# A change to a kernel

A Trainium2 kernel in raw Bass. Each change is traced through the code before it is run; then its result is given, and at the end why.

## The inputs

From the reference program:

~~~python
kernel_name = 'mk_xattn_ffn_d1_seqx_r4_0a30d2'
~~~

The reference program's inputs, by name, type and shape:

~~~text
x: float32 [128, 128, 256]
ctx_1024: float32 [128, 128, 256]
L0_xattn_wq: float32 [256, 256]
L0_xattn_wk: float32 [256, 256]
L0_xattn_wv: float32 [256, 256]
L0_xattn_wo: float32 [256, 256]
L0_ffn_W_in: float32 [256, 1024]
L0_ffn_b_in: float32 [1024]
L0_ffn_W_out: float32 [1024, 256]
L0_ffn_b_out: float32 [256]
~~~

## The kernel

This version passes the check below. Parts that the changes do not touch are left out, as marked.

~~~python
from contextlib import ExitStack
import concourse.bass as bass
from concourse import mybir
ALU = mybir.AluOpType
ACT = mybir.ActivationFunctionType
F32 = mybir.dt.float32
F16 = mybir.dt.float16
I16 = mybir.dt.int16
I32 = mybir.dt.int32
U32 = mybir.dt.uint32
AX_X = mybir.AxisListType.X
AX_XY = mybir.AxisListType.XY
RMAX = bass.bass_isa.ReduceOp.max
P = 128
HD = 16
NH = P // HD
NF = P // 2
KTOP = 4
UNROLL = 8
PEELED = 8
LAST = 5
INT16 = 32767.0
INT8 = 127.0
TINY = 1e-8
EPS = 1e-5
OUT_AFTER = (2, 4, 6, 7)
C_DFT = 0
C_INV = C_DFT + P
C_ID = C_INV
C_MASK = C_ID + P
C_IOTA = C_MASK + P
C_LOW = C_IOTA + HD
C_KEEP = C_LOW + 1
C_ALL = C_KEEP + 3
W_UP = 64.0
Q_DOWN = 2.0 ** -22
G_UP = P / 2.0
CORR_UP = W_UP * W_UP * Q_DOWN * G_UP
# ... lines 39 to 42 left out
    table = np.zeros((P, C_ALL), np.float64)
# ... lines 44 to 58 left out
    table[:, C_ID:C_ID + P] = np.eye(P)
    table[:, C_MASK:C_MASK + P] = (t[:, None] % NH) == (t[None, :] % NH)
    table[:, C_IOTA:C_IOTA + HD] = np.arange(HD)
    table[:, C_LOW] = t // NH + P
    keep = (t % NF != 0).astype(np.float64)
    table[:, C_KEEP] = keep * Q_DOWN
    table[:, C_KEEP + 1] = -keep * Q_DOWN
    table[:, C_KEEP + 2] = (1 - keep) * Q_DOWN
    return table.astype(np.float32), inv16
def xattn_ffn_kernel(nc, x, ctx_in, ctx_turned, wq, wk, wv, wo, w_in, b_in, w_out, b_out, table, inv_table, out, x1_dram):
    B, L, D = x.shape
    FF = w_in.shape[0]
    DC = D // P
    FC = FF // P
    PAIRS = B // 2
    QUADS = B // 4
    assert L == P and DC == 2 and (PAIRS - PEELED) % UNROLL == 0 and QUADS % 2 == 0
    x_v = x.rearrange("(n b) l d -> n l b d", b=2)
    c_v = ctx_in.rearrange("(n b) l d -> n l b d", b=2)
# ... lines 78 to 80 left out
    with ExitStack() as ctx:
        def sb(name, shape, dt):
            return ctx.enter_context(nc.sbuf_tensor(name, shape, dt))
        def sem(name):
            return ctx.enter_context(nc.semaphore(name))
# ... lines 86 to 103 left out
        hmax = sb("hmax", [P, QUADS, FC], F32)
# ... lines 105 to 108 left out
        wout_rel = sb("wout_rel", [P, FC], F32)
        z_scale = sb("z_scale", [P, FC], F32)
        one = sb("one", [P, 12], F32)
        x_amax, x_up, h_amax, h_up, y_scale, wo_top, wo_topr, wo_part, xm_part, hm_part = [
            one[:, n:n + 1] for n in range(10)]
        ARENA = 14700
        arena = sb("arena", [P, ARENA], F32)
        at = [0]
        def cut(n, words, shape):
            a = at[0]
            at[0] += n * words
            assert at[0] <= ARENA
            return [arena[:, a + k * words:a + (k + 1) * words].rearrange(shape[0], **shape[1]) for k in range(n)]
        PAIR = ("p (b d) -> p b d", dict(b=2))
        FOUR = ("p (c b l) -> p c b l", dict(c=2, b=2))
# ... lines 124 to 129 left out
        HALVES = ("p (s k) -> p s k", dict(s=2))
# ... lines 131 to 140 left out
        SMALL = ("p (g k) -> p g k", dict(g=4))
# ... lines 142 to 161 left out
        half = cut(1, 2, ("p (b d) -> p b d", dict(b=2)))[0]
        raw = xnt[:, :, :, :, :].rearrange("p n c b l -> p (n c b l)")[:, PAIRS * 512 - 10240:PAIRS * 512]
        w_in_raw = raw[:, 0:2048].rearrange("p (c d) -> p c d", c=FC)
        w_out_raw = raw[:, 2048:4096].rearrange("p (c n) -> p c n", c=FC)
        w_in_i = raw[:, 4096:5120].bitcast(I16).rearrange("p (c d) -> p c d", c=FC)
        w_out_i = raw[:, 5120:6144].bitcast(I16).rearrange("p (c d) -> p c d", c=FC)
        w_in_qt = raw[:, 6144:8192].rearrange("p (c d) -> p c d", c=FC)
        w_attn_raw = raw[:, 8192:10240].rearrange("p (w c n) -> p w c n", w=4, c=DC)
        at = [0]
        xi = cut(1, 512, ("p (k) -> p k", {}))[0].bitcast(I16).rearrange("p (c n t) -> p c n t", c=2, n=2)
        hid = cut(4, 512, ("p (k) -> p k", {}))
        hq = [v.bitcast(I16) for v in cut(2, 256, ("p (k) -> p k", {}))]
        gbuf = [v.bitcast(F16).rearrange("p (s f t) -> p s f t", s=2, f=FC)
                for v in cut(2, FC * 512, ("p (k) -> p k", {}))]
        yq = cut(1, 2048, ("p (m b d) -> p m b d", dict(m=2, b=4)))[0]
        bank = [ctx.enter_context(nc.psum_tensor(f"bank{n}", [P, 512], F32)) for n in range(8)]
        four = lambda n: bank[n][:, :].rearrange("p (c b l) -> p c b l", c=2, b=2)
        freq = lambda n: bank[n][:, :].rearrange("p (c r b f) -> p c r b f", c=2, r=2, b=2)
        pair = lambda n: bank[n][:, :].rearrange("p (b d) -> p b d", b=2)
        names = """const_in direct_in weights_in w_in_loaded ffn_in w_in_rounded w_in_back w_in_ready
            half_ready p1 p2 rstd1 rstd2 ln1 ln1_stats ln2_stats front_cf front_fx
            cf_out fx_out v_done k_done q_done vt_out q_out q_patched terms_done sums_done inv_done
            sc_top hd_done top_done shift_done exp_done w16_done wrep_done mt_done mt_out ot_done
            ot_out ot_low fx_low cf_low sum_high cs_ready ct_high ct_ready w_high w_split y_done x1_done xn1_done xnt_done xnt_out xmax_part x_chain w_chain ln_chain
            wo_chain sc_chain xmax_all xmax_done x_scale wtop_all xi_done xhi_done xlo_done b_mm
            b_gelu b_max hmax_part hmax_all h_scale c_mm c_gelu c_hq c_hi c_lo c_y c_x1b
            c_out""".split()
        S = {n: sem("s_" + n) for n in names}
        s_x_in = [sem(f"s_x_in{n}") for n in range(UNROLL)]
        s_t_in = sem("s_t_in")
        s_c_in = [sem(f"s_c_in{n}") for n in range(2)]
        s_x1_st = sem("s_x1_st")
        s_x1_ld = [sem(f"s_x1_ld{n}") for n in range(2)]
        s_out = [sem(f"s_out{n}") for n in range(2)]
        def wait(eng, s, n):
            if isinstance(n, int) and n <= 0:
                return
            eng.wait_ge(s, n)
        def upto(n):
            return min(n, PAIRS) if isinstance(n, int) else n
        s_passed = sem("s_passed")
        def wait_apart(eng, s, n):
            eng.wait_ge(s, n)
            if not isinstance(n, int):
                eng.sem_inc(s_passed, 1)
        def steps(eng, step, last=LAST):
            for t in range(PEELED):
                step(t, t % UNROLL)
            with eng.Fori(PEELED // UNROLL, PAIRS // UNROLL) as j:
                for k in range(UNROLL):
                    step(j * UNROLL + k, k)
            for t in range(PAIRS, PAIRS + last):
                step(t, t % UNROLL)
        def active(t, lagged):
            if isinstance(t, int):
                return 0 <= t - lagged < PAIRS
            return True
        def landed(t, n):
            return 16 * (t // 2 + 1) if isinstance(t, int) else (t - n % 2) * 8 + 16
        block = ctx.enter_context(nc.Block())
        @block.sync
        def _(sp):
            sp.dma_start(w_in_raw, w_in.rearrange("(c p) d -> p c d", p=P)).then_inc(S["w_in_loaded"], 16)
            sp.dma_start(cst[:, :], table).then_inc(S["const_in"], 16)
            sp.dma_start(w_out_raw, w_out.rearrange("(c p) n -> p c n", p=P)).then_inc(S["ffn_in"], 16)
            def rows(v, p):
                if isinstance(p, int):
                    return v[p]
                names = "abcde"[:len(v.shape) - 1]
                return v[(bass.ds(p, 1),) + (slice(None),) * (len(v.shape) - 1)].rearrange(
                    f"n {' '.join(names)} -> (n {names[0]}) {' '.join(names[1:])}")
            def load_x(t, n):
                wait(sp, S["x1_done"], t - (UNROLL - 1))
                sp.dma_start(xin[n], rows(x_v, t)).then_inc(s_x_in[n], 16)
            def load_context(t, n):
                wait(sp, S["front_cf"], t - 1)
                sp.dma_start(cin[n % 2], rows(c_v, t)).then_inc(s_c_in[n % 2], 16)
            def load_turned(p):
                wait(sp, S["ct_ready"], p)
                sp.dma_start(cturn, rows(ctx_turned, p)).then_inc(s_t_in, 16)
            load_x(0, 0)
            load_context(0, 0)
            for n, w in enumerate((wq, wv, wo, wk)):
                sp.dma_start(w_attn_raw[:, n, :, :], w.rearrange("(c p) n -> p c n", p=P)).then_inc(S["weights_in"], 16)
            sp.dma_start(inv16[:, :, :, :], inv_table).then_inc(S["direct_in"], 16)
            load_x(1, 1)
            load_context(1, 1)
            sp.dma_start(b_in_sb[:, :], b_in.rearrange("(c p) -> p c", p=P), allow_slow_non_contiguous=True).then_inc(S["ffn_in"], 16)
            sp.dma_start(b_out_sb[:, :], b_out.rearrange("(a n) -> a n", a=1).broadcast_to([P, D])).then_inc(S["ffn_in"], 16)
            def step(t, n):
                if active(t, 0) and not (isinstance(t, int) and t < 2):
                    load_x(t, n)
                if active(t, 1) and not (isinstance(t, int) and t < 3):
                    load_context(t - 1, n - 1)
                if active(t, LAST + 1):
                    p = t - (LAST + 1)
                    wait(sp, S["x1_done"], p + 1)
                    sp.dma_start(rows(x1_v, p), x1).then_inc(s_x1_st, 16)
                if active(t, 2):
                    load_turned(t - 2)
            steps(sp, step, LAST + 1)
            sp.wait_ge(s_x1_st, 16 * PAIRS)
            sp.wait_ge(S["rstd2"], PAIRS)
            sp.wait_ge(S["xnt_out"], PAIRS)
            def load_x1(q, m):
                wait(sp, s_out[m], 16 * ((q - m) // 2) if isinstance(q, int) else (q - m) * 8)
                sp.dma_start(yq[:, m, :, :], rows(x1_q, q)).then_inc(s_x1_ld[m], 16)
            def store(q, m):
                wait(sp, S["c_out"], q + 1)
                sp.dma_start(rows(out_q, q), yq[:, m, :, :]).then_inc(s_out[m], 16)
            load_x1(0, 0)
            load_x1(1, 1)
            with sp.Fori(0, QUADS // 2 - 1) as i:
                for m in range(2):
                    store(i * 2 + m, m)
                    load_x1(i * 2 + (m + 2), m)
            store(QUADS - 2, 0)
            store(QUADS - 1, 1)
            for m in range(2):
                sp.wait_ge(s_out[m], 16 * (QUADS // 2))
        @block.tensor
        def _(pe):
            pe.wait_ge(S["const_in"], 16)
            pe.wait_ge(S["w_in_rounded"], 1)
# ... lines 286 to 292 left out
            PARTS = ((0, 0), (1, 0), (0, 1))
            def dft_context(p, n):
                m = n % 2
                wait(pe, s_c_in[m], landed(p, n))
                wait(pe, S["cf_low"], p)
                for c in range(DC):
                    for b in range(2):
                        last = nc.tensor.matmul(freq(1)[:, c, :, b, :], cin[m][:, b, c * P:(c + 1) * P], dft, start=True, stop=True)
                last.then_inc(S["front_cf"], 1)
            def dft_norm(p, n):
                m = n % 2
                wait(pe, S["ln1"], p + 1)
                wait(pe, S["fx_low"], p)
                for c in range(DC):
                    for b in range(2):
                        last = nc.tensor.matmul(freq(2)[:, c, :, b, :], xn[:, b, c * P:(c + 1) * P], dft, start=True, stop=True)
                last.then_inc(S["front_fx"], 1)
            def project_k(p):
                wait(pe, S["cf_low"], p + 1)
                wait(pe, S["terms_done"], p)
                for r in range(2):
                    for c in range(DC):
                        for n, (i, j) in enumerate(PARTS):
                            last = nc.tensor.matmul(bank[3][:, r * D:(r + 1) * D], cf16[:, i, c, r, :], w16[:, j, 3, c, :],
                                                    start=c == 0 and n == 0, stop=c == DC - 1 and n == 2)
                last.then_inc(S["k_done"], 1)
# ... lines 319 to 336 left out
            def mixing(p):
                wait(pe, S["wrep_done"], p + 1)
                wait(pe, S["x1_done"], p)
                for c in range(DC):
                    for b in range(2):
                        last = nc.tensor.transpose(four(0)[:, c, b, :], wrep[:, 2 * c + b, :, :].rearrange("p r h -> p (r h)"), ident)
                last.then_inc(S["mt_done"], 1)
            def turn_ln2(p, n):
                wait(pe, S["xn1_done"], p + 1)
                wait(pe, S["ot_out"], upto(p + 2))
                for c in range(DC):
                    for b in range(2):
                        last = nc.tensor.transpose(four(7)[:, c, b, :], xn1[:, b, c * P:(c + 1) * P], ident)
                last.then_inc(S["xnt_done"], 1)
            def attend(p, n):
                wait(pe, S["mt_out"], p + 1)
                wait(pe, S["vt_out"], p + 1)
                wait(pe, S["xnt_out"], p - 1)
                for c in range(DC):
                    for b in range(2):
                        last = nc.tensor.matmul(four(7)[:, c, b, :], vt[n % 2][:, c, b, :], mt[:, c, b, :], start=True, stop=True)
                last.then_inc(S["ot_done"], 1)
# ... lines 359 to 397 left out
            steps(pe, step)
            pe.wait_ge(S["top_done"], PAIRS)
            pe.wait_ge(S["x1_done"], PAIRS)
            pe.wait_ge(S["xnt_out"], PAIRS)
            def hidden(q, f, b):
                for s in range(2):
                    for c in range(DC):
                        rhs = xq[:, bass.ds(q, 1), s, c, :].rearrange("p q t -> p (q t)")
                        last = nc.tensor.matmul(bank[b][:, :], win16[:, c, f * P:(f + 1) * P], rhs,
                                                start=s == 0 and c == 0, stop=s == 1 and c == DC - 1)
                return last
            with pe.Fori(0, QUADS) as q:
                pe.wait_ge(S["xlo_done"], q + 1)
                for f in range(FC):
                    pe.wait_ge(S["b_gelu"], q * FC + (f + 1))
                    hidden(q, f, f).then_inc(S["b_mm"], 1)
            pe.wait_ge(S["b_gelu"], (QUADS + 1) * FC)
            def output(q, m, tchunk):
                wait(pe, S["c_out"], q)
                for f in range(FC):
                    wait(pe, S["c_lo"], q * FC + (f + 1))
                    for s in range(2):
                        last = nc.tensor.matmul(bank[4 + tchunk][:, 0:D], gbuf[m][:, s, f, tchunk * P:(tchunk + 1) * P],
                                                wout16[:, f, :], start=f == 0 and s == 0, stop=f == FC - 1 and s == 1)
                last.then_inc(S["c_y"], 1)
            def quad(q, m, has_hidden, has_output):
                for f in range(FC):
                    if has_hidden:
                        wait(pe, S["c_gelu"], q * FC + (f - 3))
                        hidden(q, f, f % 4).then_inc(S["c_mm"], 1)
                    if has_output and f in OUT_AFTER:
                        output(q - 1, 1 - m, OUT_AFTER.index(f))
            quad(0, 0, True, False)
            quad(1, 1, True, True)
            with pe.Fori(1, QUADS // 2) as i:
                quad(i * 2, 0, True, True)
                quad(i * 2 + 1, 1, True, True)
            quad(QUADS, 0, False, True)
        @block.scalar
        def _(act):
            def copy(dst, src, done):
                nc.scalar.activation(dst, src, ACT.Copy).then_inc(S[done], 1)
            act.wait_ge(S["weights_in"], 64)
            nc.scalar.activation(w16[:, 0], w_attn_raw, ACT.Copy, scale=W_UP).then_inc(S["w_high"], 1)
            for f in range(FC // 2):
                act.wait_ge(S["w_in_back"], f + 1)
                last = nc.scalar.activation(win16[:, :, f * P:(f + 1) * P], bank[f][:, 0:D].rearrange("p (c e) -> p c e", c=DC), ACT.Copy)
            last.then_inc(S["w_in_ready"], 1)
            act.wait_ge(S["w_in_ready"], 2)
            def normalize(dst, src, rs, nm, done):
                for b in range(2):
                    last = nc.scalar.activation(dst[:, b, :], src[:, b, :], ACT.Identity, bias=nm[:, b, :], scale=rs[:, b, :])
                last.then_inc(S[done], 1)
            def step(t, n):
                if active(t, 3):
                    p, m = t - 3, (n - 3) % 2
                    act.wait_ge(S["shift_done"], p + 1)
                    wait(act, S["w16_done"], p - 1)
                    nc.scalar.activation(ex[m], shift, ACT.Exp, scale=1.0 / CORR_UP).then_inc(S["exp_done"], 1)
                if active(t, 1):
                    p = t - 1
# ... lines 459 to 469 left out
                if active(t, 3):
                    p, m = t - 3, (n - 3) % 2
                    act.wait_ge(S["v_done"], p + 1)
                    wait(act, S["ot_done"], p - 1)
                    nc.scalar.activation(vt[m].rearrange("p c b l -> p (c b l)"), bank[6][:, :], ACT.Copy, scale=1.0 / W_UP).then_inc(S["vt_out"], 1)
                if active(t, 2):
                    p, m = t - 2, n % 2
# ... lines 477 to 479 left out
                if active(t, 1):
# ... lines 481 to 484 left out
                    nc.scalar.activation(qs[:, 1, :], bank[4][:, D:2 * D], ACT.Copy, scale=keep)
                    nc.scalar.activation(qs[:, 2, :], bank[4][:, 0:D], ACT.Copy, scale=minus_keep).then_inc(S["q_out"], 1)
                if active(t, 5):
                    p, m = t - 5, (n - 5) % 2
                    act.wait_ge(S["rstd2"], p + 1)
                    wait(act, S["xmax_part"], p)
                    wait(act, S["xnt_done"], p)
# ... lines 492 to 510 left out
                    act.wait_ge(S["xnt_done"], p + 1)
                    dst = xnt[:, p, :, :, :] if isinstance(p, int) else xnt[:, bass.ds(p, 1), :, :, :].rearrange("p n c b l -> p (n c) b l")
                    copy(dst, four(7), "xnt_out")
            steps(act, step)
            act.wait_ge(S["x_scale"], 1)
            def gelu(dst, b, f, done):
                nc.scalar.activation(dst, bank[b][:, :], ACT.Gelu, bias=b_in_sb[:, f:f + 1],
                                     scale=z_scale[:, f:f + 1]).then_inc(S[done], 1)
            act.nop().then_inc(S["b_gelu"], FC)
            def first(q):
                for f in range(FC):
                    act.wait_ge(S["b_mm"], q * FC + (f + 1))
                    act.wait_ge(S["b_max"], q * FC + (f + 1))
                    gelu(hid[f % 4], f, f, "b_gelu")
            first(0)
            with act.Fori(1, QUADS) as q:
                first(q)
            act.wait_ge(S["h_scale"], 1)
            def quad(q):
                for f in range(FC):
                    act.wait_ge(S["c_mm"], q * FC + (f + 1))
                    wait(act, S["c_hq"], q * FC + (f - 3))
                    gelu(hid[f % 4], f % 4, f, "c_gelu")
            quad(0)
            with act.Fori(1, QUADS) as q:
                quad(q)
        @block.gpsimd
        def _(pool):
            pool.wait_ge(S["wo_chain"], 1)
            nc.gpsimd.partition_all_reduce(wo_top, wo_part, P, RMAX).then_inc(S["wtop_all"], 1)
            pool.wait_ge(S["w_in_ready"], 2)
            nc.gpsimd.memset(half, -0.5).then_inc(S["half_ready"], 1)
            pool.wait_ge(S["half_ready"], 1)
            def rstd(p, m, mv, rs, nm, stats, chain, taken, done):
                pool.wait_ge(S[stats], p + 1)
                wait_apart(pool, S[stats], p + 1)
                if not isinstance(p, int) or p > 1:
                    wait_apart(pool, S[taken], p - 1)
                nc.gpsimd.tensor_scalar(nm[m], mv[m][:, :, 0:1], -1.0, None, ALU.mult)
                nc.gpsimd.tensor_scalar(rs[m], mv[m][:, :, 1:2], EPS, None, ALU.add).then_inc(S[chain], 1)
                pool.wait_ge(S[chain], p * 2 + 1)
                nc.gpsimd.tensor_tensor(rs[m], rs[m], half, ALU.pow).then_inc(S[chain], 1)
                pool.wait_ge(S[chain], p * 2 + 2)
                nc.gpsimd.tensor_tensor(nm[m], nm[m], rs[m], ALU.mult).then_inc(S[done], 1)
            def step(t, n):
                if active(t, 2):
                    p = t - 2
                    pool.wait_ge(S["terms_done"], p + 1)
                    wait(pool, S["cs_ready"], p)
                    nc.gpsimd.tensor_tensor(csum, prod[:, :, 0, :], prod[:, :, 1, :], ALU.add).then_inc(S["sums_done"], 1)
                if active(t, 2):
                    p = t - 2
                    pool.wait_ge(S["sum_high"], p + 1)
                    nc.gpsimd.tensor_tensor(cs16[:, 1], csum, cs16[:, 0], ALU.subtract).then_inc(S["cs_ready"], 1)
                if active(t, 5):
                    rstd(t - 5, (n - 5) % 2, mv2, rs2, nm2, "ln2_stats", "p2", "xn1_done", "rstd2")
                if active(t, 0):
                    rstd(t, n % 2, mv1, rs1, nm1, "ln1_stats", "p1", "ln1", "rstd1")
                if active(t, 4):
                    pool.wait_ge(S["ot_out"], t - 4 + 1)
                    nc.gpsimd.tensor_tensor(ot16[:, 1], ot32, ot16[:, 0], ALU.subtract).then_inc(S["ot_low"], 1)
                if active(t, 2):
                    p, m = t - 2, n % 2
                    pool.wait_ge(S["ct_high"], p + 1)
                    nc.gpsimd.tensor_tensor(ct16[:, 1], cturn, ct16[:, 0], ALU.subtract).then_inc(S["ct_ready"], 1)
            steps(pool, step)
            pool.wait_ge(S["sc_chain"], 1)
            nc.gpsimd.partition_all_reduce(x_amax, xm_part, P, RMAX).then_inc(S["xmax_all"], 1)
            pool.wait_ge(S["hmax_part"], 1)
            nc.gpsimd.partition_all_reduce(h_amax, hm_part, P, RMAX).then_inc(S["hmax_all"], 1)
            def bias(q, m):
                wait(pool, s_x1_ld[m], 16 * ((q - m) // 2 + 1) if isinstance(q, int) else (q - m) * 8 + 16)
                nc.gpsimd.tensor_tensor(yq[:, m, :, :], yq[:, m, :, :], b_out_sb[:, :].unsqueeze(1).broadcast_to([P, 4, D]),
                                        ALU.add).then_inc(S["c_x1b"], 1)
            with pool.Fori(0, QUADS // 2) as i:
                bias(i * 2, 0)
                bias(i * 2 + 1, 1)
        @block.vector
        def _(dve):
            V = nc.vector
            chain = [0]
            def link(ins):
                chain[0] += 1
                ins.then_inc(S["w_chain"], 1)
                dve.wait_ge(S["w_chain"], chain[0])
            def round_rows(raw, top_, up, ints):
                link(V.tensor_reduce(top_[:, :], raw, AX_X, ALU.max, apply_absolute_value=True))
                link(V.tensor_scalar(top_[:, :], top_[:, :], TINY, None, ALU.max))
                link(V.reciprocal(up[:, :], top_[:, :]))
                link(V.tensor_scalar(up[:, :], up[:, :], INT8, None, ALU.mult))
                link(V.tensor_tensor(ints, raw, up[:, :].unsqueeze(2).broadcast_to([P, FC, D]), ALU.mult))
# ... lines 602 to 605 left out
            flat = lambda v: v.rearrange("p w c n -> p (w c n)")
            V.scalar_tensor_tensor(flat(w16[:, 1]), flat(w_attn_raw), W_UP, flat(w16[:, 0]), ALU.mult, ALU.subtract).then_inc(S["w_split"], 1)
            dve.wait_ge(S["ffn_in"], 48)
            round_rows(w_out_raw, wout_max, wout_up, w_out_i)
            V.tensor_copy(wout16[:, :, :], w_out_i)
            V.tensor_reduce(wo_part, wout_max[:, :], AX_X, ALU.max).then_inc(S["wo_chain"], 1)
            for f in range(FC // 2, FC):
                dve.wait_ge(S["w_in_back"], f + 1)
# ... lines 614 to 619 left out
            def statistics1(t, n):
                wait(dve, s_x_in[n], 16 * (t // UNROLL + 1) if isinstance(t, int) else (t - n) * (16 // UNROLL) + 16)
                wait(dve, S["ln1_stats"], t)
                for b in range(2):
                    last = V.bn_stats(st1[:, b, :], xin[n][:, b, :])
                last.then_inc(S["ln_chain"], 1)
            def moments1(t, n):
                m = n % 2
                wait_apart(dve, S["ln_chain"], t + 1)
                if not isinstance(t, int) or t > 1:
                    wait_apart(dve, S["rstd1"], t - 1)
                for b in range(2):
                    last = V.bn_aggr(mv1[m][:, b, :], st1[:, b, :])
                last.then_inc(S["ln1_stats"], 1)
            def spread(p, n):
                m = n % 2
                dve.wait_ge(S["hd_done"], p + 1)
                V.tensor_tensor(hot, cst[:, C_IOTA:C_IOTA + HD].unsqueeze(1).unsqueeze(3).broadcast_to([P, 4, HD, KTOP]),
                                head_dim_i.unsqueeze(2).broadcast_to([P, 4, HD, KTOP]), ALU.is_equal).then_inc(S["w_chain"], 1)
                dve.wait_ge(S["exp_done"], p + 1)
                V.tensor_reduce(ssum[:, :, 0:1], ex[m], AX_X, ALU.add).then_inc(S["w_chain"], 1)
            def select(p, n):
                m = n % 2
                dve.wait_ge(S["w_chain"], p * 5 + (base + 1))
                V.tensor_tensor(hot, hot, ex[m].unsqueeze(2).broadcast_to([P, 4, HD, KTOP]), ALU.mult).then_inc(S["w_chain"], 1)
                dve.wait_ge(S["w_chain"], p * 5 + (base + 2))
                V.reciprocal(rsum[:, :, 0:1], ssum[:, :, 0:1]).then_inc(S["w_chain"], 1)
                dve.wait_ge(S["w_chain"], p * 5 + (base + 3))
                wait(dve, S["wrep_done"], p)
                V.tensor_reduce(wmix, hot, AX_X, ALU.add).then_inc(S["w_chain"], 1)
            def weigh(p):
                dve.wait_ge(S["w_chain"], p * 5 + (base + 5))
                V.tensor_tensor(wmix, wmix, rsum[:, :, 0:1].broadcast_to([P, 4, HD]), ALU.mult).then_inc(S["w16_done"], 1)
            def mix_out(p):
                dve.wait_ge(S["mt_done"], p + 1)
                wait(dve, S["ot_done"], p)
                V.tensor_tensor(mt.rearrange("p c b l -> p (c b) l"), four(0).rearrange("p c b l -> p (c b) l"),
                                mask.unsqueeze(1).broadcast_to([P, 4, P]), ALU.mult).then_inc(S["mt_out"], 1)
            def take_low(dst, src, high, ready, done, p):
                dve.wait_ge(S[ready], p + 1)
                V.tensor_tensor(dst, src, high, ALU.subtract).then_inc(S[done], 1)
            def patch_q(p):
                dve.wait_ge(S["q_out"], p + 1)
                V.scalar_tensor_tensor(qs[:, 2, :], bank[4][:, D:2 * D], drop, qs[:, 2, :], ALU.mult, ALU.add).then_inc(S["q_patched"], 1)
            def products(p):
                dve.wait_ge(S["k_done"], p + 1)
                wait(dve, S["cs_ready"], p)
                ps = bank[3][:, :].rearrange("p (r e) -> p r e", r=2)
                V.tensor_tensor(prod[:, 0, :, :], qs[:, 0:2, :], ps, ALU.mult)
                dve.wait_ge(S["q_patched"], p + 1)
                V.tensor_tensor(prod[:, 1, :, :], qs[:, 1:3, :], ps, ALU.mult).then_inc(S["terms_done"], 1)
            def residual(p, n):
                dve.wait_ge(S["y_done"], p + 1)
                wait(dve, s_x1_st, p * 16)
                wait(dve, S["xn1_done"], p)
                V.scalar_tensor_tensor(x1, pair(0), 1.0 / W_UP, xin[n], ALU.mult, ALU.add).then_inc(S["x1_done"], 1)
            def statistics2(p):
                dve.wait_ge(S["x1_done"], p + 1)
                wait(dve, S["ln2_stats"], p)
                for b in range(2):
                    last = V.bn_stats(st2[:, b, :], x1[:, b, :])
                last.then_inc(S["x_chain"], 1)
            def moments2(p, n):
                m = n % 2
                wait_apart(dve, S["x_chain"], p + 1)
                if not isinstance(p, int) or p > 1:
                    wait_apart(dve, S["rstd2"], p - 1)
                for b in range(2):
                    last = V.bn_aggr(mv2[m][:, b, :], st2[:, b, :])
                last.then_inc(S["ln2_stats"], 1)
            def magnitude(p, n):
                wait_apart(dve, S["xn1_done"], p + 1)
                V.tensor_reduce(xmax[:, bass.ds(p, 1)], xn1, AX_XY, ALU.max, apply_absolute_value=True).then_inc(S["xmax_part"], 1)
            def top_values(p, n):
                m = n % 2
                wait_apart(dve, S["inv_done"], p + 1)
                for g in range(4):
                    last = V.max(top[m][:, g, :], four(5)[:, g // 2, g % 2, :])
                last.then_inc(S["sc_top"], 1)
            def top_places(p, n):
                m = n % 2
                dve.wait_ge(S["sc_top"], p * 2 + 1)
                wait(dve, S["exp_done"], p)
                V.tensor_tensor(shift, top[m][:, :, 0:KTOP], top[m][:, :, 0:1].broadcast_to([P, 4, KTOP]), ALU.subtract).then_inc(S["shift_done"], 1)
                for g in range(4):
                    last = V.max_index(lag[m][:, g, :], top[m][:, g, :], four(5)[:, g // 2, g % 2, :])
                last.then_inc(S["top_done"], 1)
            def negate_lags(p, n):
                m = n % 2
                dve.wait_ge(S["top_done"], p + 1)
                V.scalar_tensor_tensor(head_dim_i, lag[m][:, :, 0:KTOP], -1.0, low.unsqueeze(1).broadcast_to([P, 4, KTOP]),
                                       ALU.mult, ALU.add).then_inc(S["sc_top"], 1)
            def head_lags(p):
                dve.wait_ge(S["sc_top"], p * 2 + 2)
                V.tensor_scalar(head_dim_i, head_dim_i, HD - 1, None, ALU.bitwise_and).then_inc(S["hd_done"], 1)
            base = chain[0]
            def step(t, n):
                if active(t, 1):
                    take_low(cf16[:, 1].rearrange("p c r k -> p (c r k)"), bank[1][:, :],
                             cf16[:, 0].rearrange("p c r k -> p (c r k)"), "cf_out", "cf_low", t - 1)
                if active(t, 5):
                    residual(t - 5, (n - 5) % UNROLL)
                if active(t, 3):
                    head_lags(t - 3)
                if active(t, 1):
                    take_low(fx16[:, 1].rearrange("p c r k -> p (c r k)"), bank[2][:, :],
                             fx16[:, 0].rearrange("p c r k -> p (c r k)"), "fx_out", "fx_low", t - 1)
                if active(t, 5):
                    statistics2(t - 5)
                if active(t, 3):
                    spread(t - 3, n - 3)
                if active(t, 5):
                    moments2(t - 5, n - 5)
                if active(t, 4):
                    mix_out(t - 4)
                if active(t, 3):
                    select(t - 3, n - 3)
                if active(t, 0):
                    statistics1(t, n)
                if active(t, 3):
                    weigh(t - 3)
                if active(t, 0):
                    moments1(t, n)
                if active(t, 1):
                    patch_q(t - 1)
                if active(t, 2):
                    top_values(t - 2, n - 2)
                if active(t, 5):
                    magnitude(t - 5, n - 5)
                if active(t, 2):
                    top_places(t - 2, n - 2)
                if active(t, 1):
                    products(t - 1)
                if active(t, 2):
                    negate_lags(t - 2, n - 2)
            steps(dve, step)
            sc = [0]
            def then(ins):
                sc[0] += 1
                ins.then_inc(S["sc_chain"], 1)
                dve.wait_ge(S["sc_chain"], sc[0])
            dve.wait_ge(S["xmax_part"], PAIRS)
            then(V.tensor_reduce(xm_part, xmax[:, :], AX_X, ALU.max))
            dve.wait_ge(S["xmax_all"], 1)
            then(V.tensor_scalar(x_amax, x_amax, TINY, None, ALU.max))
            then(V.reciprocal(x_up, x_amax))
            then(V.tensor_scalar(x_up, x_up, INT16, None, ALU.mult))
            then(V.tensor_scalar(z_scale[:, :], win_max[:, :], x_amax, 1.0 / INT8, ALU.mult, ALU.mult))
            V.tensor_scalar(z_scale[:, :], z_scale[:, :], 1.0 / INT16, None, ALU.mult).then_inc(S["x_scale"], 1)
            def round_x(q):
                src = xnt[:, bass.ds(q * 2, 2), :, :, :].rearrange("p n c b l -> p c n (b l)")
                wait(dve, S["xlo_done"], q)
                V.tensor_scalar(xi, src, x_up, None, ALU.mult).then_inc(S["xi_done"], 1)
                dve.wait_ge(S["xi_done"], q + 1)
                V.tensor_copy(xq[:, bass.ds(q, 1), 0, :, :].rearrange("p q c t -> p (q c t)"),
                              xi.rearrange("p c n t -> p (c n t)")).then_inc(S["xhi_done"], 1)
                dve.wait_ge(S["xhi_done"], q + 1)
                V.tensor_tensor(xq[:, bass.ds(q, 1), 1, :, :].rearrange("p q c t -> p (q c t)"),
                                xi.rearrange("p c n t -> p (c n t)"),
                                xq[:, bass.ds(q, 1), 0, :, :].rearrange("p q c t -> p (q c t)"),
                                ALU.subtract).then_inc(S["xlo_done"], 1)
            dve.wait_ge(S["xnt_out"], PAIRS)
            round_x(0)
            V.engine_nop().then_inc(S["b_max"], 4)
            def largest(q):
                for f in range(FC):
                    dve.wait_ge(S["b_gelu"], q * FC + (f + 1 + FC))
                    V.tensor_reduce(hmax[:, bass.ds(q, 1), f], hid[f % 4], AX_X, ALU.max, apply_absolute_value=True).then_inc(S["b_max"], 1)
            with dve.Fori(0, QUADS - 1) as q:
                round_x(q + 1)
                largest(q)
            largest(QUADS - 1)
            dve.wait_ge(S["b_max"], 4 + QUADS * FC)
            V.tensor_reduce(hm_part, hmax[:, :, :], AX_XY, ALU.max).then_inc(S["hmax_part"], 1)
            dve.wait_ge(S["hmax_all"], 1)
            then(V.tensor_scalar(h_amax, h_amax, TINY, None, ALU.max))
            then(V.reciprocal(h_up, h_amax))
            then(V.tensor_scalar(y_scale, h_amax, wo_top, 1.0 / INT8, ALU.mult, ALU.mult))
            then(V.tensor_scalar(y_scale, y_scale, 1.0 / INT16, None, ALU.mult))
            V.tensor_scalar(h_up, h_up, INT16, None, ALU.mult).then_inc(S["h_scale"], 1)
            dve.wait_ge(S["h_scale"], 1)
            def round_h(q, m):
                for f in range(FC):
                    dve.wait_ge(S["c_gelu"], q * FC + (f + 1))
                    V.tensor_scalar(hq[f % 2], hid[f % 4], h_up, None, ALU.mult).then_inc(S["c_hq"], 1)
                    if f == 0:
                        wait(dve, S["c_y"], (q - 1) * 4)
                    dve.wait_ge(S["c_hq"], q * FC + (f + 1))
                    V.tensor_scalar(gbuf[m][:, 0, f, :], hq[f % 2], wout_rel[:, f:f + 1], None, ALU.mult).then_inc(S["c_hi"], 1)
                    dve.wait_ge(S["c_hi"], q * FC + (f + 1))
                    V.scalar_tensor_tensor(gbuf[m][:, 1, f, :], hq[f % 2], wout_rel[:, f:f + 1], gbuf[m][:, 0, f, :],
                                           ALU.mult, ALU.subtract).then_inc(S["c_lo"], 1)
            def finish(q, m):
                dve.wait_ge(S["c_x1b"], q + 1)
                for k in range(4):
                    dve.wait_ge(S["c_y"], q * 4 + (k + 1))
                    last = V.scalar_tensor_tensor(yq[:, m, k, :], bank[4 + k][:, 0:D], y_scale, yq[:, m, k, :], ALU.mult, ALU.add)
                last.then_inc(S["c_out"], 1)
            dve.wait_ge(s_x1_st, 16 * PAIRS)
            round_h(0, 0)
            round_h(1, 1)
            finish(0, 0)
            with dve.Fori(1, QUADS // 2) as i:
                round_h(i * 2, 0)
                finish(i * 2 - 1, 1)
                round_h(i * 2 + 1, 1)
                finish(i * 2, 0)
            finish(QUADS - 1, 1)
_INS = ["x", "ctx_1024", "ctx_turned", "L0_xattn_wq", "L0_xattn_wk", "L0_xattn_wv", "L0_xattn_wo",
        "L0_ffn_W_in", "L0_ffn_b_in", "L0_ffn_W_out", "L0_ffn_b_out"]
def kernel(**inputs):
    import numpy as _np
    import concourse.bacc as _bacc
    from concourse import mybir as _mybir
    from concourse.bass_utils import run_bass_kernel_spmd as _run
    nc = _bacc.Bacc("TRN2", target_bir_lowering=False, num_devices=1)
    arrays, args = {}, []
    c = _np.asarray(inputs["ctx_1024"])
    turned = c.reshape(c.shape[0] // 2, 2, P, 2, P).transpose(0, 4, 3, 1, 2).reshape(-1, P, 2, 2 * P)
    inputs = dict(inputs, ctx_turned=turned)
    for name in _INS:
        a = _np.asarray(inputs[name])
        if name.endswith("W_in"):
            a = a.T
        if name[-2:] in ("wq", "wk", "wv"):
            a = a.reshape(2 * P, NH, 2, HD).transpose(0, 2, 3, 1).reshape(a.shape)
        a = _np.ascontiguousarray(a)
        arrays[f"in_{name}"] = a
        args.append(nc.dram_tensor(f"in_{name}", a.shape, _mybir.dt.from_np(a.dtype), kind="ExternalInput").ap())
    for name, table in zip(("table", "inverse_table"), constants()):
        arrays[name] = table
        args.append(nc.dram_tensor(name, table.shape, _mybir.dt.from_np(table.dtype), kind="ExternalInput").ap())
    shape = inputs["x"].shape
    args.append(nc.dram_tensor("out_0", shape, _mybir.dt.float32, kind="ExternalOutput").ap())
    args.append(nc.dram_tensor("x1_scratch", shape, _mybir.dt.float32, kind="Internal").ap())
    xattn_ffn_kernel(nc, *args)
    return _run(nc, [arrays], core_ids=[0]).results[0]["out_0"]
~~~

## The check

Each version is built for the chip and then run in the instruction-level simulator with its race detector on. The run must end, and the outputs must be finite and agree with the reference within bounds. A version can fail by a data race, a semaphore race, a deadlock, NaN or inf, wrong values, a read of memory that it has not written, or a refusal by the build. The simulator fills memory that was never written with NaN and refuses most reads of bytes that still belong to an earlier tile.

## Change 1, to the kernel above

~~~diff
--- before.py
+++ after.py
@@ -23,7 +23,9 @@
 INT8 = 127.0
 TINY = 1e-8
 EPS = 1e-5
-OUT_AFTER = (2, 4, 6, 7)
+SAVED = 3
+FINISH_AT = 5
+OUT_AFTER = (SAVED + 1, SAVED + 2, SAVED + 3, SAVED + 4)
 C_DFT = 0
 C_INV = C_DFT + P
 C_ID = C_INV
@@ -65,7 +67,7 @@
     table[:, C_KEEP + 1] = -keep * Q_DOWN
     table[:, C_KEEP + 2] = (1 - keep) * Q_DOWN
     return table.astype(np.float32), inv16
-def xattn_ffn_kernel(nc, x, ctx_in, ctx_turned, wq, wk, wv, wo, w_in, b_in, w_out, b_out, table, inv_table, out, x1_dram):
+def xattn_ffn_kernel(nc, x, ctx_in, ctx_turned, wq, wk, wv, wo, w_in, b_in, w_out, b_out, table, inv_table, out, x1_dram, h_dram):
     B, L, D = x.shape
     FF = w_in.shape[0]
     DC = D // P
@@ -168,11 +170,12 @@
         w_in_qt = raw[:, 6144:8192].rearrange("p (c d) -> p c d", c=FC)
         w_attn_raw = raw[:, 8192:10240].rearrange("p (w c n) -> p w c n", w=4, c=DC)
         at = [0]
-        xi = cut(1, 512, ("p (k) -> p k", {}))[0].bitcast(I16).rearrange("p (c n t) -> p c n t", c=2, n=2)
-        hid = cut(4, 512, ("p (k) -> p k", {}))
-        hq = [v.bitcast(I16) for v in cut(2, 256, ("p (k) -> p k", {}))]
-        gbuf = [v.bitcast(F16).rearrange("p (s f t) -> p s f t", s=2, f=FC)
-                for v in cut(2, FC * 512, ("p (k) -> p k", {}))]
+        hidden_in = cut(1, SAVED * 512, ("p (f t) -> p f t", dict(f=SAVED)))[0]
+        xi = hidden_in[:, 0, :].bitcast(I16).rearrange("p (c n t) -> p c n t", c=2, n=2)
+        hid = cut(2, 512, ("p (k) -> p k", {}))
+        hq = [v.bitcast(I16) for v in cut(4, 256, ("p (k) -> p k", {}))]
+        halls = cut(2, FC * 512, ("p (f t) -> p f t", dict(f=FC)))
+        gbuf = [v.rearrange("p f t -> p (f t)").bitcast(F16).rearrange("p (s f t) -> p s f t", s=2, f=FC) for v in halls]
         yq = cut(1, 2048, ("p (m b d) -> p m b d", dict(m=2, b=4)))[0]
         bank = [ctx.enter_context(nc.psum_tensor(f"bank{n}", [P, 512], F32)) for n in range(8)]
         four = lambda n: bank[n][:, :].rearrange("p (c b l) -> p c b l", c=2, b=2)
@@ -192,6 +195,8 @@
         s_c_in = [sem(f"s_c_in{n}") for n in range(2)]
         s_x1_st = sem("s_x1_st")
         s_x1_ld = [sem(f"s_x1_ld{n}") for n in range(2)]
+        s_h_st = [sem(f"s_h_st{n}") for n in range(2)]
+        s_h_ld = sem("s_h_ld")
         s_out = [sem(f"s_out{n}") for n in range(2)]
         def wait(eng, s, n):
             if isinstance(n, int) and n <= 0:
@@ -218,6 +223,7 @@
             return True
         def landed(t, n):
             return 16 * (t // 2 + 1) if isinstance(t, int) else (t - n % 2) * 8 + 16
+        NEW = FC - SAVED
         block = ctx.enter_context(nc.Block())
         @block.sync
         def _(sp):
@@ -261,18 +267,31 @@
                     load_turned(t - 2)
             steps(sp, step, LAST + 1)
             sp.wait_ge(s_x1_st, 16 * PAIRS)
-            sp.wait_ge(S["rstd2"], PAIRS)
-            sp.wait_ge(S["xnt_out"], PAIRS)
+            def store_hidden(q, m):
+                sp.wait_ge(S["b_gelu"], q * FC + (FC + SAVED))
+                sp.dma_start(rows(h_dram, q), halls[m][:, 0:SAVED, :].rearrange("p f t -> p (f t)")).then_inc(s_h_st[m], 16)
+            with sp.Fori(0, QUADS // 2) as i:
+                for m in range(2):
+                    store_hidden(i * 2 + m, m)
+            for m in range(2):
+                sp.wait_ge(s_h_st[m], 16 * (QUADS // 2))
+            def load_hidden(q):
+                wait(sp, S["c_hq"], (q - 1) * FC + SAVED)
+                sp.dma_start(hidden_in.rearrange("p f t -> p (f t)"), rows(h_dram, q)).then_inc(s_h_ld, 16)
             def load_x1(q, m):
                 wait(sp, s_out[m], 16 * ((q - m) // 2) if isinstance(q, int) else (q - m) * 8)
                 sp.dma_start(yq[:, m, :, :], rows(x1_q, q)).then_inc(s_x1_ld[m], 16)
             def store(q, m):
-                wait(sp, S["c_out"], q + 1)
+                wait(sp, S["c_out"], (q + 1) * 4)
                 sp.dma_start(rows(out_q, q), yq[:, m, :, :]).then_inc(s_out[m], 16)
+            sp.wait_ge(S["xlo_done"], QUADS)
+            load_hidden(0)
             load_x1(0, 0)
             load_x1(1, 1)
+            load_hidden(1)
             with sp.Fori(0, QUADS // 2 - 1) as i:
                 for m in range(2):
+                    load_hidden(i * 2 + (m + 2))
                     store(i * 2 + m, m)
                     load_x1(i * 2 + (m + 2), m)
             store(QUADS - 2, 0)
@@ -413,18 +432,20 @@
                     hidden(q, f, f).then_inc(S["b_mm"], 1)
             pe.wait_ge(S["b_gelu"], (QUADS + 1) * FC)
             def output(q, m, tchunk):
-                wait(pe, S["c_out"], q)
+                wait(pe, S["c_out"], (q - 1) * 4 + (tchunk + 1))
+                dst = bank[5 + tchunk // 2][:, (tchunk % 2) * D:(tchunk % 2 + 1) * D]
                 for f in range(FC):
                     wait(pe, S["c_lo"], q * FC + (f + 1))
                     for s in range(2):
-                        last = nc.tensor.matmul(bank[4 + tchunk][:, 0:D], gbuf[m][:, s, f, tchunk * P:(tchunk + 1) * P],
+                        last = nc.tensor.matmul(dst, gbuf[m][:, s, f, tchunk * P:(tchunk + 1) * P],
                                                 wout16[:, f, :], start=f == 0 and s == 0, stop=f == FC - 1 and s == 1)
                 last.then_inc(S["c_y"], 1)
             def quad(q, m, has_hidden, has_output):
-                for f in range(FC):
+                for f in range(SAVED, FC):
+                    k = f - SAVED
                     if has_hidden:
-                        wait(pe, S["c_gelu"], q * FC + (f - 3))
-                        hidden(q, f, f % 4).then_inc(S["c_mm"], 1)
+                        wait(pe, S["c_gelu"], (q - 1) * NEW + (k + 1))
+                        hidden(q, f, k).then_inc(S["c_mm"], 1)
                     if has_output and f in OUT_AFTER:
                         output(q - 1, 1 - m, OUT_AFTER.index(f))
             quad(0, 0, True, False)
@@ -517,23 +538,41 @@
                 nc.scalar.activation(dst, bank[b][:, :], ACT.Gelu, bias=b_in_sb[:, f:f + 1],
                                      scale=z_scale[:, f:f + 1]).then_inc(S[done], 1)
             act.nop().then_inc(S["b_gelu"], FC)
-            def first(q):
+            def first(q, m):
                 for f in range(FC):
                     act.wait_ge(S["b_mm"], q * FC + (f + 1))
-                    act.wait_ge(S["b_max"], q * FC + (f + 1))
-                    gelu(hid[f % 4], f, f, "b_gelu")
-            first(0)
-            with act.Fori(1, QUADS) as q:
-                first(q)
+                    wait(act, S["b_max"], (q - 2) * FC + (f + 1))
+                    if f == 0:
+                        wait(act, s_h_st[m], 16 * ((q - m) // 2) if isinstance(q, int) else (q - m) * 8)
+                    gelu(halls[m][:, f, :], f, f, "b_gelu")
+            first(0, 0)
+            first(1, 1)
+            with act.Fori(1, QUADS // 2) as i:
+                first(i * 2, 0)
+                first(i * 2 + 1, 1)
             act.wait_ge(S["h_scale"], 1)
-            def quad(q):
-                for f in range(FC):
-                    act.wait_ge(S["c_mm"], q * FC + (f + 1))
-                    wait(act, S["c_hq"], q * FC + (f - 3))
-                    gelu(hid[f % 4], f % 4, f, "c_gelu")
-            quad(0)
-            with act.Fori(1, QUADS) as q:
-                quad(q)
+            def to_int(q, f, src):
+                wait(act, S["c_lo"], q * FC + (f - 3))
+                nc.scalar.activation(hq[f % 4], src, ACT.Copy, scale=h_up).then_inc(S["c_hq"], 1)
+            def quad(q, m):
+                act.wait_ge(s_h_ld, q * 16 + 16)
+                for f in range(SAVED):
+                    to_int(q, f, hidden_in[:, f, :])
+                for f in range(SAVED, FC):
+                    k = f - SAVED
+                    act.wait_ge(S["c_mm"], q * NEW + (k + 1))
+                    wait(act, S["c_hq"], q * FC + (f - 1) if k > 1 else (q - 1) * FC + (FC - 1 + k))
+                    gelu(hid[(m * NEW + k) % 2], k, f, "c_gelu")
+                    if k > 0:
+                        act.wait_ge(S["c_gelu"], q * NEW + k)
+                        to_int(q, f - 1, hid[(m * NEW + k - 1) % 2])
+                act.wait_ge(S["c_gelu"], q * NEW + NEW)
+                to_int(q, FC - 1, hid[(m * NEW + NEW - 1) % 2])
+            quad(0, 0)
+            quad(1, 1)
+            with act.Fori(1, QUADS // 2) as i:
+                quad(i * 2, 0)
+                quad(i * 2 + 1, 1)
         @block.gpsimd
         def _(pool):
             pool.wait_ge(S["wo_chain"], 1)
@@ -721,25 +760,25 @@
                     residual(t - 5, (n - 5) % UNROLL)
                 if active(t, 3):
                     head_lags(t - 3)
+                if active(t, 5):
+                    statistics2(t - 5)
                 if active(t, 1):
                     take_low(fx16[:, 1].rearrange("p c r k -> p (c r k)"), bank[2][:, :],
                              fx16[:, 0].rearrange("p c r k -> p (c r k)"), "fx_out", "fx_low", t - 1)
-                if active(t, 5):
-                    statistics2(t - 5)
-                if active(t, 3):
-                    spread(t - 3, n - 3)
                 if active(t, 5):
                     moments2(t - 5, n - 5)
                 if active(t, 4):
                     mix_out(t - 4)
                 if active(t, 3):
-                    select(t - 3, n - 3)
+                    spread(t - 3, n - 3)
                 if active(t, 0):
                     statistics1(t, n)
                 if active(t, 3):
-                    weigh(t - 3)
+                    select(t - 3, n - 3)
                 if active(t, 0):
                     moments1(t, n)
+                if active(t, 3):
+                    weigh(t - 3)
                 if active(t, 1):
                     patch_q(t - 1)
                 if active(t, 2):
@@ -759,6 +798,7 @@
                 ins.then_inc(S["sc_chain"], 1)
                 dve.wait_ge(S["sc_chain"], sc[0])
             dve.wait_ge(S["xmax_part"], PAIRS)
+            dve.wait_ge(s_x1_st, 16 * PAIRS)
             then(V.tensor_reduce(xm_part, xmax[:, :], AX_X, ALU.max))
             dve.wait_ge(S["xmax_all"], 1)
             then(V.tensor_scalar(x_amax, x_amax, TINY, None, ALU.max))
@@ -780,16 +820,22 @@
                                 ALU.subtract).then_inc(S["xlo_done"], 1)
             dve.wait_ge(S["xnt_out"], PAIRS)
             round_x(0)
-            V.engine_nop().then_inc(S["b_max"], 4)
-            def largest(q):
+            def largest(q, m):
                 for f in range(FC):
                     dve.wait_ge(S["b_gelu"], q * FC + (f + 1 + FC))
-                    V.tensor_reduce(hmax[:, bass.ds(q, 1), f], hid[f % 4], AX_X, ALU.max, apply_absolute_value=True).then_inc(S["b_max"], 1)
-            with dve.Fori(0, QUADS - 1) as q:
-                round_x(q + 1)
-                largest(q)
-            largest(QUADS - 1)
-            dve.wait_ge(S["b_max"], 4 + QUADS * FC)
+                    V.tensor_reduce(hmax[:, bass.ds(q, 1), f], halls[m][:, f, :], AX_X, ALU.max,
+                                    apply_absolute_value=True).then_inc(S["b_max"], 1)
+            with dve.Fori(0, QUADS // 2 - 1) as i:
+                round_x(i * 2 + 1)
+                largest(i * 2, 0)
+                round_x(i * 2 + 2)
+                largest(i * 2 + 1, 1)
+            round_x(QUADS - 1)
+            largest(QUADS - 2, 0)
+            largest(QUADS - 1, 1)
+            for m in range(2):
+                dve.wait_ge(s_h_st[m], 16 * (QUADS // 2))
+            dve.wait_ge(S["b_max"], QUADS * FC)
             V.tensor_reduce(hm_part, hmax[:, :, :], AX_XY, ALU.max).then_inc(S["hmax_part"], 1)
             dve.wait_ge(S["hmax_all"], 1)
             then(V.tensor_scalar(h_amax, h_amax, TINY, None, ALU.max))
@@ -798,33 +844,38 @@
             then(V.tensor_scalar(y_scale, y_scale, 1.0 / INT16, None, ALU.mult))
             V.tensor_scalar(h_up, h_up, INT16, None, ALU.mult).then_inc(S["h_scale"], 1)
             dve.wait_ge(S["h_scale"], 1)
-            def round_h(q, m):
-                for f in range(FC):
-                    dve.wait_ge(S["c_gelu"], q * FC + (f + 1))
-                    V.tensor_scalar(hq[f % 2], hid[f % 4], h_up, None, ALU.mult).then_inc(S["c_hq"], 1)
+            def round_h(q, m, has_output=True):
+                def high(f):
+                    dve.wait_ge(S["c_hq"], q * FC + (f + 1))
                     if f == 0:
                         wait(dve, S["c_y"], (q - 1) * 4)
-                    dve.wait_ge(S["c_hq"], q * FC + (f + 1))
-                    V.tensor_scalar(gbuf[m][:, 0, f, :], hq[f % 2], wout_rel[:, f:f + 1], None, ALU.mult).then_inc(S["c_hi"], 1)
+                    V.tensor_scalar(gbuf[m][:, 0, f, :], hq[f % 4], wout_rel[:, f:f + 1], None, ALU.mult).then_inc(S["c_hi"], 1)
+                def rest(f):
                     dve.wait_ge(S["c_hi"], q * FC + (f + 1))
-                    V.scalar_tensor_tensor(gbuf[m][:, 1, f, :], hq[f % 2], wout_rel[:, f:f + 1], gbuf[m][:, 0, f, :],
+                    V.scalar_tensor_tensor(gbuf[m][:, 1, f, :], hq[f % 4], wout_rel[:, f:f + 1], gbuf[m][:, 0, f, :],
                                            ALU.mult, ALU.subtract).then_inc(S["c_lo"], 1)
-            def finish(q, m):
-                dve.wait_ge(S["c_x1b"], q + 1)
-                for k in range(4):
-                    dve.wait_ge(S["c_y"], q * 4 + (k + 1))
-                    last = V.scalar_tensor_tensor(yq[:, m, k, :], bank[4 + k][:, 0:D], y_scale, yq[:, m, k, :], ALU.mult, ALU.add)
-                last.then_inc(S["c_out"], 1)
-            dve.wait_ge(s_x1_st, 16 * PAIRS)
-            round_h(0, 0)
+                high(0)
+                for f in range(1, FC):
+                    high(f)
+                    rest(f - 1)
+                    if has_output and f >= FINISH_AT and f - FINISH_AT < 3:
+                        finish(q - 1, 1 - m, f - FINISH_AT)
+                rest(FC - 1)
+                if has_output:
+                    finish(q - 1, 1 - m, 3)
+            def finish(q, m, k):
+                if k == 0:
+                    dve.wait_ge(S["c_x1b"], q + 1)
+                dve.wait_ge(S["c_y"], q * 4 + (k + 1))
+                V.scalar_tensor_tensor(yq[:, m, k, :], bank[5 + k // 2][:, (k % 2) * D:(k % 2 + 1) * D], y_scale, yq[:, m, k, :],
+                                       ALU.mult, ALU.add).then_inc(S["c_out"], 1)
+            round_h(0, 0, False)
             round_h(1, 1)
-            finish(0, 0)
             with dve.Fori(1, QUADS // 2) as i:
                 round_h(i * 2, 0)
-                finish(i * 2 - 1, 1)
                 round_h(i * 2 + 1, 1)
-                finish(i * 2, 0)
-            finish(QUADS - 1, 1)
+            for k in range(4):
+                finish(QUADS - 1, 1, k)
 _INS = ["x", "ctx_1024", "ctx_turned", "L0_xattn_wq", "L0_xattn_wk", "L0_xattn_wv", "L0_xattn_wo",
         "L0_ffn_W_in", "L0_ffn_b_in", "L0_ffn_W_out", "L0_ffn_b_out"]
 def kernel(**inputs):
@@ -852,5 +903,6 @@
     shape = inputs["x"].shape
     args.append(nc.dram_tensor("out_0", shape, _mybir.dt.float32, kind="ExternalOutput").ap())
     args.append(nc.dram_tensor("x1_scratch", shape, _mybir.dt.float32, kind="Internal").ap())
+    args.append(nc.dram_tensor("hidden_scratch", (shape[0] // 4, P, SAVED * 4 * P), _mybir.dt.float32, kind="Internal").ap())
     xattn_ffn_kernel(nc, *args)
     return _run(nc, [arrays], core_ids=[0]).results[0]["out_0"]
~~~

### Trace

1. Hunks in order.
 - Constants: `SAVED = 3`, `FINISH_AT = 5`, `OUT_AFTER` becomes (4, 5, 6, 7).
 - Signature: `h_dram` scratch is added.
 - Arena: `hidden_in` (`xi` inside it), `hid` 2, `hq` 4, `halls` aliased by `gbuf`, `yq`.
 - Semaphores: `s_h_st[2]`, `s_h_ld`; `NEW = FC - SAVED`.
 - SP: stores and loads hidden rows; two waits leave, `xlo_done` arrives; `store` counts `c_out` by 4.
 - PE: five hidden tiles per quad in banks 0-4; outputs in halves of banks 5 and 6.
 - ACT: first pass writes `halls`; rounding to int16 moves here.
 - DVE: step reorder, `s_x1_st` wait moved earlier, `largest` on `halls`, `round_h` with interleaved `finish`.
 - Host: `hidden_scratch`.

2. Sizes. `w_in_raw` has 2048 words for FC rows of 256, so FC = 8 and NEW = 5. Arena words: 1536 + 1024 + 1024 + 8192 + 2048 = 13824, below 14700. `hidden_scratch` is (QUADS, 128, 1536), and `halls[m][:, 0:SAVED, :]` flattens to 128 x 1536. The shapes agree.

3. Can the first pass overwrite attention buffers, now that `halls` starts at word 3584? ACT waits `x_scale`, which follows `xmax_part` = PAIRS and the added `dve.wait_ge(s_x1_st, 16 * PAIRS)`. So the last normalization and every `x1` store have ended. ACT itself waited for the last `xnt_done`. `yq` is loaded only after `xlo_done` = QUADS, which covers the removed `rstd2` and `xnt_out` waits. Closed.

4. First pass. ACT quads 0 and 1 skip the reuse waits. Quad 2 waits `b_max` >= f+1 and `s_h_st[0]` >= 16; quad 3 waits `s_h_st[1]` >= 16. Store q waits `b_gelu` >= 8q+11, which is the nop's 8 plus three tiles of q. Only one store per semaphore is in flight, because the next quad of that parity starts after the previous landed. DVE's loop covers `largest` 0..QUADS-3 and `round_x` up to QUADS-2; the tail finishes both. PE needs `xlo_done` q+1, always issued before `largest(q)` blocks. No cycle.

5. Does `load_hidden(0)` overwrite `xi` or read unwritten DRAM? SP waits both `s_h_st` at their final values, then `xlo_done` QUADS. Later loads wait `c_hq` >= 8(q-1)+3, after ACT consumed the three rows, which itself needed `s_h_ld` 16q. One load is in flight at a time, so the Trainium skill's DMA page, with its warning about two DMAs sharing a semaphore, is respected.

6. Is `gbuf` written over live `halls`? DVE waits both final `s_h_st` and `b_max` QUADS*FC before it continues. Closed.

7. ACT rings. `to_int` waits `c_lo` >= 8q+f-3, which frees the slot of four tiles earlier. `hid` indices run 0,1,0,1,0 for m = 0 and 1,0,1,0,1 for m = 1. At k = 0 the wait is 8(q-1)+7, so the previous quad's f = 6 was rounded; at k = 1 it is 8q, f = 7; at k > 1 it is 8q+f-1, tile f-2. All match the two-slot ring. `scale=h_up` is a [P,1] operand like the existing `scale=keep`.

8. DVE reorder. Per p, `spread` still adds two to `w_chain` and `select` three, in that order. `mix_out(t-4)` now precedes `spread(t-3)`; its `mt_done` needs `weigh(t-4)` from the prior step. `spread` raises only `w_chain`, so no new cycle shows. PE's own step list is partly left out.

9. Second-pass progress. For q = 1: PE hidden f = 3 and f = 4, then output(0,0), which needs `c_lo` 8. DVE's `finish(0,0,0)` after f = 5 needs `c_y` 1 and `c_x1b` 1; both come without needing that finish. `high(0)` waits `c_y` 4(q-1), which frees `gbuf[m]`. SP order at i = 0 is `load_hidden(2)`, store 0, `load_x1(2)`; quad 2's finish comes in `round_h(3)`. The last four finishes follow PE's `quad(QUADS, 0, False, True)`. No deadlock.

10. PSUM banks 5 and 6: can PE write one half while DVE reads the other? First bank 5. `finish(q,·,0)` runs after `high(5)` of quad q+1, needing that quad's `to_int(5)`. That follows gelu f = 6, which waits the `c_mm` of hidden f = 6. PE issued output(q,1) before that hidden tile, and matmuls complete in program order per the Trainium skill's page on TensorE. So bank 5 is quiet when finish 0 reads it.

11. Bank 6. `finish(q,·,2)` runs at f = 7, after `high(7)` and `rest(6)` of quad q+1. Those need `to_int(7)`, hence gelu f = 7, hence hidden f = 7. But output(q,3) comes after hidden f = 7: `hidden(q, f, k)` and then `if has_output and f in OUT_AFTER`. Its destination is `bank[6][:, 256:512]`. `finish` k = 2 reads `bank[6][:, 0:256]` after only `c_y` >= 4q+3, which is output(q,2). Output(q,3) waits `c_out` >= 4(q-1)+4, a previous quad. Does `c_lo` order them? Output(q,3) needs `c_lo` of quad q, already complete. Neither side waits for the other.

12. Concrete trip, q = 0: DVE passes `c_y` >= 3 and reads bank 6 for chunk 2; PE may be in the sixteen matmuls of chunk 3 in bank 6, all partitions. `c_y` = 4 is awaited only by `finish` k = 3. The Trainium skill's PSUM page states that a TensorE write and a VectorE read of one bank and quadrant collide even at disjoint columns. Before, each chunk had its own bank through `bank[4 + tchunk]`, which kept this away. Usual timing may hide it: gelu f = 7, then two roundings and DVE work stand between hidden f = 7 and finish 2, roughly the length of chunk 3's matmuls.

13. A second such pair: output(q,2) waits `c_out` for finish(q-1,2), while finish(q-1,3) reads the other half of bank 6. It follows `rest(7)` of quad q on DVE, and no printed wait of output(q,2) covers it. Output(q,0) against finish(q-1,1) is closed, since that finish precedes `rest(7)` and its `c_lo`.

14. Weighing. Slots, counts, DRAM round trip and progress close. Remaining is the unordered sharing of bank 6 between output chunk 3 and `finish` chunk 2, with chunk 2 against the prior chunk 3 behind it. The bytes are disjoint, so a byte-level detector would stay silent and the values would agree; a bank-level one reports it. The forecast is a PSUM bank conflict, with real doubt about that granularity.

Verdict before the run: it fails with a data race (chance of passing: 45 in 100).

### Result

The version failed with a data race.

~~~text
PsumBankConflict: PSUM bank conflict (core 0): DVE READ(bank5) and the earlier PE WRITE(bank5) both use PSUM bank 5, partitions 0-31, and nothing orders them: the earlier instruction is PE instruction #6282 and engine DVE is only synchronized with PE instructions through #6248.
Prior Instruction I-2383 :  PE Matmult out=[dt.float32@bank5_set:[[512, 128], [1, 256]]] in=[dt.float16@wout16_set+1024:[[2048, 128], [1, 256]], dt.float16@arena_set+21504:[[29400, 128], [1, 128]]] start_tensor_calc=False stop_tensor_calc=False tile_size=(128, 128) tile_position=(0, 0) 
Current Instruction I-6288 : DVE TensorScalarPtr wait:S[s_c_y]>=2 out=[dt.float32@arena_set+12032:[[14700, 128], [1, 256]]] in=[dt.float32@bank5_set+256:[[512, 128], [1, 256]], dt.float32@one_set+4:[[12, 128], [1, 1]], dt.float32@arena_set+12032:[[14700, 128], [1, 256]]] op0=AluOpType.mult reverse0=False op1=AluOpType.add reverse1=False apply_transpose=False is_tensor_scalar_addr=False is_scalar_tensor_tensor=True is_tensor_tensor_scan=False negate_second_output=False  update:S[s_c_out]++1
~~~

## Trying a fix

The DVE read is `finish(0, 0, 1)`: `s_c_y>=2`, bank5 offset 256, yq word 12032. The PE write is bank5 offset 0 with gbuf offset 21504, which is m = 1, s = 1, f = 4: `output(1, 1, 0)`. Step 13 closed this pair too early. That output waits only `c_out` >= 1 and takes `c_lo` tile by tile; `rest(4)` supplies 13, yet the read comes later, after `rest(5)`. The new `dst` line put two chunks in one bank with waits per chunk. A repair can make both sides wait per bank: PE for both earlier finishes, DVE for both outputs. This also closes the bank 6 pairs of steps 12 and 13. Adding bank 7 gives only three banks for four chunks, so waits are the smaller cure.

~~~diff
--- before.py
+++ after.py
@@ -433,5 +433,5 @@
             pe.wait_ge(S["b_gelu"], (QUADS + 1) * FC)
             def output(q, m, tchunk):
-                wait(pe, S["c_out"], (q - 1) * 4 + (tchunk + 1))
+                wait(pe, S["c_out"], (q - 1) * 4 + (tchunk // 2 + 1) * 2)
                 dst = bank[5 + tchunk // 2][:, (tchunk % 2) * D:(tchunk % 2 + 1) * D]
                 for f in range(FC):
@@ -867,5 +867,5 @@
                 if k == 0:
                     dve.wait_ge(S["c_x1b"], q + 1)
-                dve.wait_ge(S["c_y"], q * 4 + (k + 1))
+                dve.wait_ge(S["c_y"], q * 4 + (k // 2 + 1) * 2)
                 V.scalar_tensor_tensor(yq[:, m, k, :], bank[5 + k // 2][:, (k % 2) * D:(k % 2 + 1) * D], y_scale, yq[:, m, k, :],
                                        ALU.mult, ALU.add).then_inc(S["c_out"], 1)
~~~

Each bank now alternates: two outputs, two finishes, then the next quad's outputs. The new risk is a deadlock. Finish 0 of quad q needs output(q,1), and finish 2 needs output(q,3); both need only quad q's `c_lo`, quad q's gelus and earlier finishes. Output(q,0) needs finish(q-1,1), which needs only outputs of q-1. No cycle results, and counts end at the same totals. A different hidden fault in the last phase remains possible. Chance of passing: 90 in 100.

The patched version passed the check.

The pass shows that the check finds nothing unordered in the patched version, which was not run on a chip. The patch cures the fault and gives up the overlap of a finish with its bank's other output. No run tests either edit alone. Bank 7, idle in the second pass, could hold chunk 3 and free bank 6 from sharing. "which needs only outputs of q-1" is false: finish(q-1,1) also follows `high(6)` and `rest(5)` of quad q.

## Why change 1 failed

The Trainium skill's PSUM page decides it: a TensorE write and a VectorE read of one bank and quadrant collide even at disjoint columns. On a chip the read can therefore return wrong data, with the collision error, when they overlap (not run). Before the change each chunk had its own bank, and `output` waited `c_out` for the whole previous quad before its first matmul.

The trace in hindsight. The forecast was right, with the right rule but another pair than the one reported.
- Steps 11 and 12 decided it, through bank 6: output(q,3) against finish k = 2. By the code that pair is unordered too, as is step 13's first pair; neither is named by the message.
- Step 10 is false for the last quad: "So bank 5 is quiet when finish 0 reads it". Its finishes follow no later hidden tile, so `c_y` >= 4q+1 leaves output(q,1) unordered there.
- Step 12 has a false side remark, "is awaited only by `finish` k = 3": for q = 0, `high(0)` of quad 2 waits `c_y` >= 4 too, but after these finishes, so the pair stays unordered.
- Step 13 is false: "Output(q,0) against finish(q-1,1) is closed". The `c_lo` of `rest(7)` holds back only f = 7; f = 0 to 5 can pass earlier.
- Step 14 is false: "Remaining is the unordered sharing of bank 6". Bank 5 is shared unordered as well.
- The doubt over granularity is settled: the check reports bank use at disjoint columns.

The patched version orders all of these pairs.

To carry over. When two output chunks are packed into one PSUM bank and share its quadrants, check each half's reader against the writers of the other half, in the same and the next quad. A wait inside an accumulation loop guards only the matmuls after it, not the group's first ones.
